# A change to a kernel

A Trainium2 kernel in raw Bass for eight cores. Each change is traced through the code before it is run; then its result is given, and at the end why.

## The inputs

From the reference program:

~~~python
kernel_name = 'mk_seq_postln_d1_jaxref_1024_f1c22a'
~~~

The reference program's inputs, by name, type and shape, before any split over the cores:

~~~text
L0_attn_src: float32 [2, 8192, 1024]
L0_attn_ln1_g: float32 [1024]
L0_attn_ln1_b: float32 [1024]
L0_attn_ln2_g: float32 [1024]
L0_attn_ln2_b: float32 [1024]
L0_attn_W1: float32 [1024, 4096]
L0_attn_b1: float32 [4096]
L0_attn_W2: float32 [4096, 1024]
L0_attn_b2: float32 [1024]
L0_ffn_Wg: float32 [8, 1024]
L0_ffn_bg: float32 [8]
L0_ffn_w1: float32 [8, 2048, 1024]
L0_ffn_w2: float32 [8, 1024, 1024]
~~~

## The kernel

This version passes the check below. Parts that the changes do not touch are left out, as marked.

~~~python
import numpy as np
import ml_dtypes
from contextlib import ExitStack
import concourse.bass as bass
import concourse.mybir as mybir
from concourse.bass_utils import run_bass_kernel_spmd
F32 = mybir.dt.float32
BF16 = mybir.dt.bfloat16
U32 = mybir.dt.uint32
I32 = mybir.dt.int32
AF = mybir.ActivationFunctionType
ALU = mybir.AluOpType
NCORE = 8
B = 2
SEQ = 8192
TOK = 2048
HALO = 256
HTOK = TOK + 2 * HALO
D = 1024
NT = 16
FC = 8
H = 16
NP = H // 2
DH = 64
VW = 2 * (DH + 1)
KT = 20
CH = 4
CT = 512
DFF = 4096
NE = 8
EPS = 1e-5
SHIFT = 80.0
CAP = 640
HALF = CAP // 2
NST = CAP // 128
FAR = 65536.0
OB = TOK - CAP
NPAIR = CH * NP
NPRO = 11
NW1 = 5
NW1E = 8
NOG = 16
NR = 18
RT = 10
SPILL = NT - RT
UNITS = (((3, 0, 4),), ((4, 0, 4),), ((1, 0, 2), (6, 2, 2)), ((2, 0, 3), (0, 0, 1)), ((7, 3, 1), (5, 1, 3)))
NU = len(UNITS)
WHERE = {}
for _u, _parts in enumerate(UNITS):
    _c = 0
    for _kt, _j0, _n in _parts:
        for _i in range(_n):
            WHERE[(_kt, _j0 + _i)] = (_u, _c)
            _c += 1
FFN0 = 64
FFN1 = FFN0 + 64 * CH
SLOTS = FFN1 + 18
def up_slot(c, m):
    return FFN0 + 64 * c + m
def down_slot(c, j, nb, q):
    return FFN0 + 64 * c + 32 + 8 * j + 4 * nb + q
def pair_slot(i):
    if i < NPRO:
        return NU * i
    c, p = divmod(i, NP)
    return FFN0 + 64 * (c - 1) + NU * (p - (NPRO - NP if c == 1 else 0))
SCORES = {pair_slot(i) + u: (i, u) for i in range(NPAIR) for u in range(NU)}
VALUES = {}
LAST_VALUES = []
for _i in range(NPAIR):
    _s = pair_slot(_i) + NU
    VALUES.update({_s: (_i, (0,)), _s + 1: (_i, (1, 2)), _s + 2: (_i, (3,))})
    LAST_VALUES.append(_s + 2)
TAKEN = {s + 1: i for i, s in enumerate(LAST_VALUES)}
def half_tile(c, d):
    return (d % 4, d // 4) if c == 0 else (d // 2, d % 2)
def halves_of(t):
    c, j = divmod(t, 4)
    return 5 + j if c == 0 else 8 * c + 2 * j + 2
# ... lines 80 to 82 left out
DIRECT = (0, 1, *range(NT - 4, NT))
NORM1 = [{_first[t] + s: t for t in range(NT)} for s in range(4)]
B2_ADD = {(_first[t] + 5 if t >= 4 else up_slot(0, 24 + 2 * t)): t for t in range(NT)}
CAST, TURN = [{_first[t] + s: t for t in range(NT)} for s in (5, 7)]
# ... lines 87 to 89 left out
TURNS = sorted([(s, 0, t) for s, t in TURN.items()] + [(s, 1, t) for s, t in UTURN.items()])
def turned_before(slot, kind):
    i = next(i for i, (s, q, _) in enumerate(TURNS) if s == slot and q == kind)
    return TURNS[i - 1][1:] if i else None
LOAD_K, LOAD_V = {}, {}
# ... lines 95 to 105 left out
TAKEN_LAST = LAST_VALUES[-1] + 2
# ... lines 107 to 112 left out
def taken_count(i):
    return i + 1 + min(max(i + 1 - 2 * NP, 0), NP)
class Core:
    def __init__(self):
# ... lines 117 to 138 left out
        self.xs = dt("xs", [NE * CAP, D], BF16, kind="Internal").ap()
        self.os = dt("os", [NE * CAP, D], BF16, kind="Internal").ap()
        self.xso = dt("xso", [NE * OB, D], BF16, kind="Internal").ap()
        self.oso = dt("oso", [NE * OB, D], BF16, kind="Internal").ap()
        self.us = dt("us", [SPILL * 128, D], F32, kind="Internal").ap()
        self.out = dt("out", [TOK, D], F32, kind="ExternalOutput").ap()
        self.last_row = {n: nc.gpsimd.to_reg(n) for n in (NE * CAP - 1, (NE - 1) * CAP - 1, (NE - 2) * CAP - 1, NE * OB - 1)}
# ... lines 146 to 148 left out
    def memory(self):
        nc = self.nc
        self.at = (nc.sbuf_base + 31) // 32 * 32
        def put(name, shape, dtype, at=None):
            size = 4 if dtype in (F32, U32, I32) else 2
            for n in shape[1:]:
                size *= n
            if at is None:
                at = self.at
                self.at += (size + 31) // 32 * 32
            return nc.alloc_sbuf_tensor_at(name, shape, dtype, offset=at)
# ... lines 160 to 188 left out
        self.warm = put("warm", [128, 1], F32)
        arena = self.at
        self.w2s = put("w2s", [128, 32, D], BF16)
        hid = self.at
        self.h = put("h", [128, 32, CT], BF16)
        ring = self.at
        self.w1s = put("w1s", [128, NW1, 1024], BF16)
        self.yt = put("yt", [128, FC, CT], BF16)
        self.e = put("e", [128, 8, 1024], BF16)
        self.kq = put("kq", [128, 2, 1024], BF16)
        self.vt = put("vt", [128, 2, 8 * VW], BF16)
        self.rows1 = put("rows1", [128, 2, D], F32)
        rows = self.at
        self.rows2 = put("rows2", [128, 2, D], F32)
        tiles = self.at
        self.x0s = put("x0s", [128, RT, D], F32)
        bf = self.at
        self.ub = put("ub", [128, 2, D], BF16)
        self.uT = put("uT", [128, D], BF16)
        self.yb = put("yb", [128, D], BF16)
        self.msk = put("msk", [128, 256], BF16)
        self.rz = put("rz", [128, 2, 8], F32)
        self.w1e = put("w1e", [128, NW1E, 1024], BF16, hid + 32768 + 2048 * NW1 + 8192)
        self.tmp = put("tmp", [128, 512], F32, bf + 6144)
        self.xr = put("xr", [128, 2, D], F32, rows - 8192)
        self.ep = put("ep", [128, 2 * NU, 1024], BF16, hid)
        self.kqp = put("kqp", [128, 4, 1024], BF16, hid + 2 * NU * 2048)
        self.tmpp = put("tmpp", [128, 512], F32, hid + 2 * NU * 2048 + 8192)
        self.vtp = put("vtp", [128, 3, 8 * VW], BF16, tiles + 8 * 4096)
        self.e1 = (put("e1a", [128, FC, 2048], BF16, ring), put("e1b", [128, FC, 2048], BF16, arena))
        self.e2 = (put("e2a", [128, FC, D], BF16, ring + 32768), put("e2b", [128, FC, D], BF16, arena + 32768))
        self.u4 = put("u4", [128, 4, D], F32, arena + 49152)
        self.u2 = put("u2", [128, 2, D], F32, rows)
        self.xrow = put("xrow", [128, 4, D], BF16, rows)
        self.og = put("og", [128, NOG, D], BF16, ring)
        self.sq = put("sq", [128, NT, D], BF16, arena)
        end = self.at
        self.at = hid
        self.xt = put("xt", [128, 2, FC, CAP], BF16)
        self.a = put("a", [128, FC, CAP], BF16)
        self.spl = put("spl", [128, 2, NT * 2], F32)
        self.wlast = put("wlast", [128, NT], F32)
        self.sort = put("sort", [128, 6, NT], F32)
        self.rowlast = put("rowlast", [128, NT], U32)
        self.var4 = put("var4", [128, 4], F32)
        self.shift = put("shift", [128, NT], F32)
        self.at = bf
        self.sg = put("sg", [128, 3, HALF], BF16)
        self.osb = put("osb", [128, 3, D], BF16)
        self.at = end
    def x(self, t):
        return self.x0s[:, t % RT, :]
    def added(self, t):
        i = DIRECT.index(t)
        return (self.x0s[:, 8 + t, :] if t < 2 else self.xr[:, t % 2, :]), 16 * (i // 2 + 1), i
    def u(self, t):
        return self.u4[:, t, :] if t < 4 else self.u2[:, t - 4, :] if t < SPILL else self.x(t)
    def exps(self, n):
        return (self.ep, n % (2 * NU), 2 * NU) if n < NU * NPRO else (self.e, n % 8, 8)
    def keys(self, i):
        if i < NPRO:
            return self.kqp, i % 4, self.d_k[i % 4], 16 * (i // 4 + 1)
        i -= NPRO
        return self.kq, i % 2, self.d_k[4 + i % 2], 16 * (i // 2 + 1)
    def values(self, i):
        if i < NPRO:
            return self.vtp, i % 3, self.d_v[i % 3], 16 * (i // 3 + 1)
        i -= NPRO
        return self.vt, i % 2, self.d_v[3 + i % 2], 16 * (i // 2 + 1)
    def w1(self, n):
        p = W1_AT[n][0]
        return self.w1s[:, p, :] if p < NW1 else self.w1e[:, p - NW1, :]
    def banks(self):
        nc = self.nc
        def banks(*wanted):
            with ExitStack() as ctx:
                return [ctx.enter_context(nc.psum_tensor(n, [128, c], d)) for n, c, d in wanted]
# ... lines 266 to 272 left out
        found = banks(*six, ("pob0", 512, F32), ("pob1", 512, F32))
        self.pgu, self.pob = [found[2 * i:2 * i + 2] for i in range(3)], found[6:8]
        self.px = banks(*[(n + "_x", c, d) for n, c, d in six], ("px0", 1024, BF16), ("px1", 1024, BF16))[6:8]
    def semaphores(self):
        sem = self.nc.alloc_semaphore
# ... lines 278 to 302 left out
        self.silued = sem("silued")
        self.out_left = sem("out_left")
        self.squared = sem("squared")
        self.done_scalar = sem("done_scalar")
# ... lines 307 to 309 left out
        self.scaled = sem("scaled")
        self.attended = sem("attended")
        self.sums1 = sem("sums1")
        self.spread1 = sem("spread1")
        self.mul1 = sem("mul1")
        self.y_done = sem("y_done")
        self.z_done = sem("z_done")
        self.sums2 = sem("sums2")
        self.spread2 = sem("spread2")
        self.mul2 = sem("mul2")
        self.add2 = sem("add2")
        self.x_added = sem("x_added")
        self.sums3 = sem("sums3")
        self.spread3 = sem("spread3")
        self.u_done = sem("u_done")
        self.zeroed = sem("zeroed")
        self.routed = sem("routed")
        self.counts = sem("counts")
        self.split = sem("split")
        self.turn_odd = sem("turn_odd")
        self.acted = sem("acted")
        self.out_right = sem("out_right")
        self.summed = sem("summed")
        self.total = sem("total")
        self.done_vector = sem("done_vector")
        self.var1, self.inv1 = sem("var1"), sem("inv1")
        self.var2, self.inv2 = sem("var2"), sem("inv2")
        self.var3, self.inv3 = sem("var3"), sem("inv3")
        self.scale_step = sem("scale_step")
        self.d_msk, self.d_idb, self.d_gc, self.d_back = sem("d_msk"), sem("d_idb"), sem("d_gc"), sem("d_back")
        self.d_small, self.d_wg, self.d_zero = sem("d_small"), sem("d_wg"), sem("d_zero")
        self.d_x = [sem(f"d_x{c}") for c in range(CH)]
        self.d_k = [sem(f"d_k{i}") for i in range(6)]
        self.d_v = [sem(f"d_v{i}") for i in range(5)]
        self.d_w2 = [[sem(f"d_w2{nb}{q}") for q in range(2)] for nb in range(2)]
        self.d_w1 = [sem(f"d_w1{i}") for i in range(NW1 + NW1E)]
        self.d_b2 = [sem(f"d_b2{i}") for i in range(4)]
        self.d_xa = [sem(f"d_xa{i}") for i in range(2)]
        self.d_xr = [sem(f"d_xr{i}") for i in range(2)]
        self.d_sp = [sem(f"d_sp{i}") for i in range(2)]
        self.d_scat = [[sem(f"d_sc{r}{k}") for k in range(2)] for r in range(2)]
        self.d_e = [[sem(f"d_e{b}_{g}") for g in range(FC // 2 + 1)] for b in range(2)]
        self.d_row = [sem(f"d_row{i}") for i in range(4)]
        self.d_os = [sem(f"d_os{i}") for i in range(3)]
        self.d_og = [sem(f"d_og{i}") for i in range(NOG // 2)]
        self.d_out = sem("d_out")
    def block(self, e, g):
        if g < FC:
            return self.e1[e % 2][:, g, :], bass.AP(
                self.w1tt.tensor, (e * FC + g) * 128 * 2048, [[2048, 128], [1, 2048]])
        g -= FC
        return self.e2[e % 2][:, 4 * g:4 * g + 4, :], bass.AP(
            self.w2r.tensor, e * 128 * 8192 + 4096 * g, [[8192, 128], [1024, 4], [1, 1024]])
def tensor_front(k):
    pe = k.nc.tensor
    for s in range(SLOTS):
        if s in SCORES:
            i, u = SCORES[s]
            n = NU * i + u
            kq, at, loaded, count = k.keys(i)
            if u == 0:
                pe.wait_ge(loaded, count)
            if i >= NPRO:
                ps = k.ps0
                pe.wait_ge(k.exped, n)
            else:
                ps = k.ps[n % 2]
                if n >= 2:
                    pe.wait_ge(k.exped, n - 1)
            col = 0
            for kt, j0, nb in UNITS[u]:
                for h in range(2):
                    r = slice(64 * h, 64 * h + 64)
                    ins = pe.matmul(ps[:, 512 * h + 128 * col:512 * h + 128 * (col + nb)],
                                    kq[r, at, 128 * kt:128 * kt + 128],
                                    kq[r, at, HALO + 128 * j0:HALO + 128 * (j0 + nb)], start=True, stop=True)
# ... lines 386 to 448 left out
        if t is not None:
            if t == 0:
                pe.wait_ge(k.d_idb, 16)
            pe.wait_ge(k.y_cast, t + 1)
            tensor_turn(k, pe, s, 0, k.yb[:]).then_inc(k.y_turned, 1)
# ... lines 454 to 477 left out
def tensor_turn(k, pe, slot, kind, rows):
    if before := turned_before(slot, kind):
        pe.wait_ge((k.y_ready, k.u_ready)[before[0]], before[1] + 1)
    for kc in range(FC):
        ins = pe.transpose(k.pyt[:, 128 * kc:128 * kc + 128], rows[:, 128 * kc:128 * kc + 128], k.idb[:])
    return ins
def tile_rows(st):
    return ((0, 2), (256, 2), (512, 1), (1, 2), (257, 2))[st]
def tile_cols(st):
    return (0, 128, None, HALF, HALF + 128)[st]
def table_tile(table, e, st):
    row, step = tile_rows(st)
    return bass.AP(table.tensor, (CAP * e + row) * D, [[step * D, 128], [1, D]])
def turned_cols(k, e, st):
    b, at = e % 2, tile_cols(st)
    if at is None:
        return ((k.xt[:, b, :, 256:HALF], 0, 2, 64), (k.xt[:, b, :, HALF + 256:CAP], 1, 2, 64))
    return ((k.xt[:, b, :, at:at + 128], 0, 1, 128),)
TURNED_AT = [{1: 3, 3: 4, **{5 + 2 * i: 5 + i for i in range(NST)}}]
TURNED_AT += [{2 + 3 * i: NST * e + NST + i for i in range(NST)} for e in range(1, NE - 1)] + [{}]
def wait_turned(k, engine, n):
    engine.wait_ge(k.turn_even, (n + 1) // 2)
    if n > 1:
        engine.wait_ge(k.turn_odd, n // 2)
def tensor_experts(k):
    pe = k.nc.tensor
# ... lines 504 to 508 left out
    for e in range(NE):
# ... lines 510 to 512 left out
        for h in range(2):
            if e == 0:
                wait_turned(k, pe, 5 if h else 3)
            elif h == 0:
                wait_turned(k, pe, NST * (e + 1))
            for g in range(FC):
                u = 16 * e + 8 * h + g
# ... lines 520 to 534 left out
                if u % 16 in TURNED_AT[e]:
                    if e:
                        pe.wait_ge(k.out_left, NST * e)
                        pe.wait_ge(k.out_right, NST * e)
                    tensor_rows(k, pe, TURNED_AT[e][u % 16])
        pe.reg_load(n_third, k.cnt8[0:1, 24 + e:25 + e])
        pe.move_shape([third], [[(1, n_third)]])
        for st in range(NST):
            n = NST * e + st
            if st == 0:
                pe.wait_ge(k.d_e[b][FC // 2], 32 * (e // 2 + 1))
                pe.wait_ge(k.acted, 16 * e + 8)
                if e + 1 < NE:
                    wait_turned(k, pe, NST * (e + 2))
            if st == 2:
                pe.wait_ge(k.acted, 16 * e + 16)
            for nb in range(2):
                if n:
                    pe.wait_ge(k.out_right if nb else k.out_left, n)
                for jc in range(FC):
                    w2 = k.e2[b][:, jc, 512 * nb:512 * nb + 512]
                    rows = k.a[:, jc, 128 * st:128 * st + 128]
                    if st == 2:
                        ins = pe.matmul(k.pob[nb][:].shape_from_register(third), rows, w2.shape_from_register(third),
                                        start=(jc == 0), stop=(jc == FC - 1))
                    else:
                        ins = pe.matmul(k.pob[nb][:], rows, w2, start=(jc == 0), stop=(jc == FC - 1))
                ins.then_inc(k.expert_out, 1)
def tensor_rows(k, pe, n):
    pe.wait_ge(k.d_row[n % 4], 16 * (n // 4 + 1))
    if n >= 2:
        pe.wait_ge(k.turn_odd if n % 2 else k.turn_even, n // 2)
    for kc in range(FC):
        ins = pe.transpose(k.px[n % 2][:, 128 * kc:128 * kc + 128], k.xrow[:, n % 4, 128 * kc:128 * kc + 128], k.idb[:])
    ins.then_inc(k.turned, 1)
def scalar_front(k):
    act = k.nc.scalar
    act.wait_ge(k.set, 1)
    for s in range(SLOTS):
        if FFN0 < s <= FFN1 and (s - 1 - FFN0) % 64 < 32:
# ... lines 575 to 578 left out
            act.wait_ge(k.upped, n + 1)
            act.activation(k.h[:, m, :], k.pr[m % 2][:], AF.Relu, bias=k.b1s[:, m:m + 1], scale=1.0
                           ).then_inc(k.hidden, 1)
        if s in SCORES:
# ... lines 583 to 590 left out
            else:
                if i >= 2:
                    act.wait_ge(k.valued, i - 1)
                ps = k.ps[n % 2]
            act.activation(e[:, place, :], ps[:], AF.Exp, bias=k.shiftc[:, 0:1], scale=1.0).then_inc(k.exped, 1)
        t = TURN.get(s - 1)
        if t is not None:
            act.wait_ge(k.y_turned, t + 1)
            act.activation(k.yt[:, :, 128 * (t % 4):128 * (t % 4) + 128],
                           bass.AP(k.pyt, 0, [[1024, 128], [128, FC], [1, 128]]), AF.Copy, bias=0.0, scale=1.0
                           ).then_inc(k.y_ready, 1)
        t = UTURN.get(s - 1)
        if t is not None:
            act.wait_ge(k.u_turned, t + 1)
            act.activation(k.uT[:], k.pyt[:], AF.Copy, bias=0.0, scale=1.0).then_inc(k.u_ready, 1)
        t = CAST.get(s)
        if t is not None:
            act.wait_ge(k.y_done, t + 1)
            if t:
                act.wait_ge(k.y_turned, t)
            act.activation(k.yb[:], k.x(t), AF.Copy, bias=0.0, scale=1.0).then_inc(k.y_cast, 1)
        t = UCAST.get(s)
        if t is not None:
            act.wait_ge(k.u_done, t + 1)
            if t == 1:
                act.wait_ge(k.d_zero, 64)
            if t >= 2:
                act.wait_ge(k.d_scat[t % 2][0], 16 * (t // 2))
                act.wait_ge(k.d_scat[t % 2][1], 16 * (t // 2))
                act.wait_ge(k.u_turned, t - 1)
            act.activation(k.ub[:, t % 2, :], k.x(t), AF.Copy, bias=0.0, scale=1.0).then_inc(k.u_cast, 1)
        t = RANK.get(s)
        if t is not None:
            act.wait_ge(k.routed, NR * t + 2)
            act.activation(k.wts[:, t, 1:2], k.v8[:, t % 2, 0:1], AF.Exp, bias=k.v8[:, t % 2, 1:2], scale=-1.0
                           ).then_inc(k.second_weight, 1)
def scalar_experts(k):
    act = k.nc.scalar
    act.activation(k.warm[:], k.shiftc[:], AF.Silu, bias=0.0, scale=1.0)
    scalar_rows(k, act, 0)
    scalar_rows(k, act, 2)
    for e in range(NE):
        for u in range(16 * e, 16 * e + 16):
            act.wait_ge(k.gated, u + 1)
            if u >= 3:
                act.wait_ge(k.acted, u - 2)
            act.activation(k.sg[:, u % 3, :], k.pgu[u % 3][0][:, 0:HALF], AF.Silu, bias=0.0, scale=1.0
                           ).then_inc(k.silued, 1)
            n = TURNED_AT[e].get(u % 16, 1)
            if n % 2 == 0:
                scalar_rows(k, act, n)
        for n in range(NST * e, NST * e + NST):
            act.wait_ge(k.expert_out, 2 * n + 1)
            if n >= 3:
                act.wait_ge(k.d_os[n % 3], 16 * (n // 3))
            act.activation(k.osb[:, n % 3, 0:512], k.pob[0][:], AF.Copy, bias=0.0, scale=1.0).then_inc(k.out_left, 1)
            if e == NE - 1:
                act.wait_ge(k.expert_out, 2 * n + 2)
                act.activation(k.osb[:, n % 3, 512:1024], k.pob[1][:], AF.Copy, bias=0.0, scale=1.0
                               ).then_inc(k.out_right, 1)
def scalar_rows(k, act, n):
    act.wait_ge(k.turned, n + 1)
    parts = turned_cols(k, *divmod(n, NST))
    for out, at, step, cols in parts:
        ins = act.activation(out, bass.AP(k.px[0], at, [[1024, 128], [128, FC], [step, cols]]), AF.Copy, bias=0.0, scale=1.0)
    ins.then_inc(k.turn_even, 1)
def vector_front(k):
    v = k.nc.vector
    v.memset(k.shiftc[:], -SHIFT).then_inc(k.set, 1)
    v.memset(k.ones[:], 1.0).then_inc(k.set, 1)
    v.memset(k.half[:], -0.5).then_inc(k.set, 1)
    v.memset(k.macc[:], 0.0).then_inc(k.set, 1)
    v.wait_ge(k.d_msk, 16)
    for s in range(SLOTS):
        if FFN0 < s <= FFN1 and (s - 1 - FFN0) % 64 >= 32 and (s - FFN0) % 4 == 0:
            c, d = (s - 1 - FFN0) // 64, ((s - 1 - FFN0) % 64 - 32) // 4
            j, nb = half_tile(c, d)
            t = 4 * c + j
            v.wait_ge(k.downed, 8 * c + d + 1)
            v.wait_ge(k.d_b2[t % 4], 16 * (t // 4 + 1))
            z = k.x0s[:, t % RT, 512 * nb:512 * nb + 512]
            v.tensor_add(z, z, k.pr[d % 2][:]).then_inc(k.z_done, 1)
        if s in TAKEN:
            vector_take(k, v, TAKEN[s])
        if s in SCORES:
            vector_mask(k, v, *SCORES[s])
        if s == up_slot(0, 31):
            v.memset(k.ub[:, 1, :], 0.0).then_inc(k.zeroed, 1)
# ... lines 679 to 683 left out
    v.tensor_copy(n, k.pl[0:1, 0:8]).then_inc(k.counts, 1)
    v.max(k.v8[0:1, 0, :], k.pl[0:1, 0:8]).then_inc(k.counts, 1)
    v.wait_ge(k.counts, 2)
    v.tensor_copy(k.cnt8[0:1, 8:9], k.v8[0:1, 0, 0:1]).then_inc(k.counts, 1)
    v.tensor_scalar(cols, n, 0.5, 0.75, ALU.mult, ALU.add).then_inc(k.counts, 1)
    v.tensor_scalar(third, n, -512.0, 512.0, ALU.add, ALU.mult).then_inc(k.counts, 1)
    v.wait_ge(k.counts, 5)
    v.tensor_scalar(k.cnt8[0:1, 24:32], third, 512.0, 1.0, ALU.min, ALU.max).then_inc(k.counts, 1)
    v.tensor_scalar(k.cnt8[0:1, 16:24], cols, float(HALF), 1.0, ALU.min, ALU.max).then_inc(k.counts, 1)
def vector_mask(k, v, i, u):
    n = NU * i + u
# ... lines 695 to 727 left out
def vector_norm1(k, v, s):
# ... lines 729 to 739 left out
    if t is not None:
        x = k.x(t)
        v.wait_ge(k.d_gc, 32)
        v.wait_ge(k.inv1, t + 1)
        v.scalar_tensor_tensor(x, x, k.stats[:, t, 0:1], k.rows1[:, 0, :], ALU.subtract, ALU.mult).then_inc(k.mul1, 1)
# ... lines 745 to 749 left out
def vector_norm2(k, v, s):
# ... lines 751 to 764 left out
    if t is not None:
        x = k.x(t)
        v.wait_ge(k.d_gc, 64)
        v.wait_ge(k.inv2, t + 1)
        v.scalar_tensor_tensor(x, x, k.stats[:, t, 0:1], k.rows2[:, 0, :], ALU.subtract, ALU.mult).then_inc(k.mul2, 1)
# ... lines 770 to 777 left out
        xr, count, _ = k.added(t)
# ... lines 779 to 799 left out
def vector_route(k, v, s):
    t = RANK.get(s)
    if t is not None:
# ... lines 803 to 807 left out
        v.wait_ge(k.routed, n + 1)
        v.max(k.v8[:, t % 2, :], lg).then_inc(k.routed, 1)
        v.wait_ge(k.routed, n + 2)
        v.max_index(k.i8[:], k.v8[:, t % 2, :], lg).then_inc(k.routed, 1)
# ... lines 812 to 845 left out
def vector_split(k, v):
# ... lines 847 to 856 left out
    v.wait_ge(k.split, 2)
    v.tensor_tensor(lo, half(1, 0), half(1, 1), ALU.min).then_inc(k.split, 1)
    v.tensor_tensor(hi, half(1, 0), half(1, 1), ALU.max).then_inc(k.split, 1)
    v.tensor_tensor(first, half(1, 0), half(1, 1), ALU.is_le).then_inc(k.split, 1)
    v.wait_ge(k.split, 5)
# ... lines 862 to 876 left out
    v.tensor_copy(col(k.rowi, 1), hi).then_inc(k.split, 1)
    v.tensor_tensor(half(0, 0), half(0, 0), half(0, 1), ALU.min).then_inc(k.split, 1)
    v.tensor_mul(w, w, first).then_inc(k.split, 1)
    v.wait_ge(k.split, 20)
    v.tensor_copy(k.rowlast[:], half(0, 0)).then_inc(k.split, 1)
    v.tensor_add(w, w, w1).then_inc(k.split, 1)
    v.tensor_add(first, w0, w1).then_inc(k.split, 1)
    v.wait_ge(k.split, 23)
    v.tensor_mul(w0, w, late).then_inc(k.split, 1)
    v.wait_ge(k.split, 24)
    v.tensor_sub(w1, first, w0).then_inc(k.split, 1)
def vector_experts(k):
    v = k.nc.vector
    vector_rows(k, v, 1)
    vector_split(k, v)
    row = 0
    for e in range(NE):
        for u in range(16 * e, 16 * e + 16):
            v.wait_ge(k.silued, u + 1)
            if e and u == 16 * e:
                v.wait_ge(k.expert_out, 2 * NST * e)
            h, g = divmod(u % 16, FC)
            for at, step, c0, c1 in ((384 if h else 0, 1, 0, 256), (256 + h, 2, 256, HALF)):
                ins = v.tensor_mul(bass.AP(k.a, CAP * g + at, [[FC * CAP, 128], [step, c1 - c0]]),
                                   k.sg[:, u % 3, c0:c1], k.pgu[u % 3][1][:, c0:c1])
            ins.then_inc(k.acted, 1)
            n = TURNED_AT[e].get(u % 16, 0)
            if n % 2:
                vector_rows(k, v, n)
            if e == NE - 1:
                vector_sum(k, v, row)
                row += 1
        if e < NE - 1:
            for n in range(NST * e, NST * e + NST):
                v.wait_ge(k.expert_out, 2 * n + 2)
                if n >= 3:
                    v.wait_ge(k.d_os[n % 3], 16 * (n // 3))
                v.tensor_copy(k.osb[:, n % 3, 512:1024], k.pob[1][:]).then_inc(k.out_right, 1)
                if e == NE - 2 and n > NST * e:
                    for i in range(2):
                        vector_sum(k, v, row)
                        row += 1
    while row < 2 * NT:
        vector_sum(k, v, row)
        row += 1
    for g, (t0, t1) in enumerate(GROUPS):
        for t in range(t0, t1):
            x = k.u(t)
            v.wait_ge(k.d_og[t // 2], 96)
            v.scalar_tensor_tensor(x, k.og[:, t, :], k.wlast[:, t:t + 1], x, ALU.mult, ALU.add,
                                   accum_out=k.stats[:, t, 0:1]).then_inc(k.total, 1)
            for q in FINISHED.get(t, ()):
                vector_finish(k, v, q)
def vector_rows(k, v, n):
    v.wait_ge(k.turned, n + 1)
    parts = turned_cols(k, *divmod(n, NST))
    for out, at, step, cols in parts:
        ins = v.tensor_copy(out, bass.AP(k.px[1], at, [[1024, 128], [128, FC], [step, cols]]))
    ins.then_inc(k.turn_odd, 1)
def vector_sum(k, v, i):
    q, t = divmod(i, NT)
    x = k.u(t)
    if i in (0, 4):
        v.wait_ge(k.d_back, 16 * (SPILL if i else 4))
    v.wait_ge(k.d_og[i // 2 % 8], 32 * (i // 16 + 1))
    if q:
        v.wait_ge(k.summed, t + 1)
    v.scalar_tensor_tensor(x, k.og[:, i % NOG, :], k.wmain[:, t, q:q + 1], x, ALU.mult, ALU.add).then_inc(k.summed, 1)
def vector_finish(k, v, t):
    if t in BY_VECTOR:
        x = k.u(t)
        v.wait_ge(k.scale_step, 4 * group_of(t) + 4)
        v.tensor_scalar(x, x, k.inv[:, t:t + 1], k.shift[:, t:t + 1], ALU.mult, ALU.add).then_inc(k.done_vector, 1)
GROUPS = ((0, 4), (4, 8), (8, 12), (12, 14), (14, 16))
def group_of(t):
    return next(g for g, (t0, t1) in enumerate(GROUPS) if t0 <= t < t1)
FINISHED = {6: (0, 1), 7: (2, 3), 10: (4, 5), 11: (6, 7), 14: (8, 9), 15: (10, 11, 12, 13, 14, 15)}
BY_VECTOR = (1, 2, 3, 5, 7, 9, 10, 11, 13, 15)
BY_SCALAR = (0, 4, 6, 8, 12, 14)
def scalar_end(k):
    act = k.nc.scalar
    for g, (t0, t1) in enumerate(GROUPS):
        for t in range(t0, t1):
            act.wait_ge(k.total, t + 1)
            act.activation(k.sq[:, t, :], k.u(t), AF.Square, bias=k.stats[:, t, 0:1], scale=-float(D),
                           accum_out=k.stats[:, t, 1:2]).then_inc(k.squared, 1)
            for q in FINISHED.get(t, ()):
                scalar_finish(k, act, q)
def scalar_finish(k, act, t):
    if t in BY_SCALAR:
        x = k.u(t)
        act.wait_ge(k.scale_step, 4 * group_of(t) + 4)
        act.activation(x, x, AF.Identity, bias=k.shift[:, t:t + 1], scale=k.inv[:, t:t + 1]).then_inc(k.done_scalar, 1)
def gpsimd_front(k):
    g = k.nc.gpsimd
# ... lines 972 to 976 left out
    for s in range(SLOTS):
# ... lines 978 to 1024 left out
        if s == _second[NT - 1] + _late[4] + 1:
            g.wait_ge(k.x_added, len(DIRECT))
            load_block(k, g, 0, FC + 1)
        t = B2_ADD.get(s)
# ... lines 1029 to 1059 left out
def gpsimd_inverse(k, g, t, at, var, inv):
    va = k.var[:, at + t % 2:at + t % 2 + 1]
    g.tensor_scalar_add(va, k.stats[:, t, 1:2], EPS).then_inc(var, 1)
    g.wait_ge(var, t + 1)
    g.tensor_tensor(k.inv[:, t:t + 1], va, k.half[:, 0:1], ALU.pow).then_inc(inv, 1)
def load_k(k, g, i):
    c, p = divmod(i, NP)
    kq, at, loaded, _ = k.keys(i)
    g.dma_start(out=kq[:, at, :], in_=bass.AP(
        k.x0f.tensor, 128 * p * HTOK + CT * c, [[HTOK, 128], [1, 2 * CT]])).then_inc(loaded, 16)
def load_v(k, g, i):
    c, p = divmod(i, NP)
    vt, at, loaded, _ = k.values(i)
    g.dma_start(out=vt[:, at, :], in_=bass.AP(
        k.x0v.tensor, p * 128 * KT * VW + 4 * c * VW, [[KT * VW, 128], [1, 8 * VW]])).then_inc(loaded, 16)
def load_w1(k, g, n):
    g.dma_start(out=k.w1(n), in_=bass.AP(
        k.W1p.tensor, (n % 32) * 128 * 1024, [[1024, 128], [1, 1024]])).then_inc(k.d_w1[W1_AT[n][0]], 16)
def load_block(k, g, e, b):
    out, in_ = k.block(e, b)
    g.dma_start(out=out, in_=in_).then_inc(k.d_e[e % 2][b // 2], 16)
def scatter(k, g, table, rows, data, last):
    return g.indirect_dma_start(out=table, out_offset=bass.IndirectOffsetOnAxis(ap=rows, axis=0), in_=data,
                                in_offset=None, bounds_check=k.last_row[last], oob_is_err=False)
def gather(k, g, out, table, rows, last):
    return g.indirect_dma_start(out=out, out_offset=None, in_=table,
                                in_offset=bass.IndirectOffsetOnAxis(ap=rows, axis=0),
                                bounds_check=k.last_row[last], oob_is_err=False)
def gpsimd_experts(k):
    g = k.nc.gpsimd
    for st in range(4):
        g.wait_ge(k.d_row[st], 16)
    for b in range(FC + 2):
        load_block(k, g, 1, b)
    for e in range(NE):
        if e == NE - 1:
            gpsimd_sums(k, g)
        if e == 1:
            for t in range(4):
                g.dma_start(out=k.u(t), in_=spilled(k, t)).then_inc(k.d_back, 16)
        if e == NE - 2:
            g.wait_ge(k.turned, NST * NE)
            for t in range(4, SPILL):
                g.dma_start(out=k.u(t), in_=spilled(k, t)).then_inc(k.d_back, 16)
        if e + 2 < NE:
            for b in range(FC + 2):
                if b < FC:
                    g.wait_ge(k.gated, 16 * e + 9 + b)
                if b == FC:
                    g.wait_ge(k.expert_out, 2 * NST * (e + 1))
                load_block(k, g, e + 2, b)
    for q in range(3):
        g.wait_ge(k.d_os[q], 16 * len(range(q, NST * NE, 3)))
    for i, (t0, t1) in enumerate(GROUPS):
        for t in range(*((0, 9), (9, 13), (13, NT))[i] if i < 3 else (0, 0)):
            g.wait_ge(k.summed, NT + t + 1)
            gather_last(k, g, t)
        gpsimd_scales(k, g, i, t0, t1)
def gpsimd_sums(k, g):
    g.wait_ge(k.split, 25)
    g.wait_ge(k.gated, 16 * (NE - 1))
    for i in range(2 * NT):
        q, t = divmod(i, NT)
        if t == 0:
            for d in range(3):
                g.wait_ge(k.d_os[d], 16 * len(range(d, NST * (NE - 2 + q), 3)))
        if q:
            g.wait_ge(k.summed, t + 1)
        n = (NE - 2 + q) * CAP
        gather(k, g, k.og[:, i % NOG, :], k.os[0:n, :], k.rowi[:, t, q:q + 1], n - 1).then_inc(k.d_og[i // 2 % 8], 16)
def gather_last(k, g, t):
    gather(k, g, k.og[:, t, :], k.os, k.rowlast[:, t:t + 1], NE * CAP - 1).then_inc(k.d_og[t // 2], 16)
def gpsimd_scales(k, g, i, t0, t1):
    n = t1 - t0
    col = lambda at: bass.AP(k.stats, 2 * t0 + at, [[2 * NT, 128], [2, n]])
    g.wait_ge(k.squared, t1)
    g.tensor_scalar(k.var4[:, 0:n], col(1), 1.0 / D ** 3, EPS, ALU.mult, ALU.add).then_inc(k.scale_step, 1)
    g.tensor_scalar_mul(k.shift[:, t0:t1], col(0), -1.0 / D).then_inc(k.scale_step, 1)
    g.wait_ge(k.scale_step, 4 * i + 1)
    g.tensor_tensor(k.inv[:, t0:t1], k.var4[:, 0:n], k.half[:, 0:n], ALU.pow).then_inc(k.scale_step, 1)
    g.wait_ge(k.scale_step, 4 * i + 3)
    g.tensor_mul(k.shift[:, t0:t1], k.shift[:, t0:t1], k.inv[:, t0:t1]).then_inc(k.scale_step, 1)
def sync_front(k):
    sp = k.nc.sync
    row = lambda src: bass.AP(src.tensor, 0, [[0, 128], [1, D]])
    sp.dma_start(out=k.msk[:], in_=k.mski).then_inc(k.d_msk, 16)
    for t in range(4):
        load_x(k, sp, t)
    sp.dma_start(out=k.idb[:], in_=k.idbi).then_inc(k.d_idb, 16)
    sp.dma_start(out=k.rows1[:, 0, :], in_=row(k.g1)).then_inc(k.d_gc, 16)
    sp.dma_start(out=k.rows1[:, 1, :], in_=row(k.c1)).then_inc(k.d_gc, 16)
    sp.dma_start(out=k.b1s[:], in_=k.b1).then_inc(k.d_small, 16)
    sp.dma_start(out=k.tri[:], in_=k.trii).then_inc(k.d_small, 16)
    sp.dma_start(out=k.rt8[:], in_=bass.AP(k.rtab.tensor, 0, [[0, 128], [8, 3], [1, 8]])).then_inc(k.d_small, 16)
    sp.dma_start(out=k.bgr[:], in_=bass.AP(k.bgi.tensor, 0, [[0, 128], [1, NE]])).then_inc(k.d_small, 16)
    for s in range(SLOTS):
# ... lines 1156 to 1163 left out
        if s == up_slot(0, 31):
            sp.wait_ge(k.d_gc, 32)
            sp.dma_start(out=k.rows2[:, 0, :], in_=row(k.g2)).then_inc(k.d_gc, 16)
            sp.dma_start(out=k.rows2[:, 1, :], in_=row(k.c2)).then_inc(k.d_gc, 16)
        if s == up_slot(0, 40):
            sp.wait_ge(k.zeroed, 1)
# ... lines 1170 to 1172 left out
        t = UNIT.get(s - 1)
        if t is not None and t < SPILL:
            sp.wait_ge(k.u_done, t + 1)
            sp.dma_start(out=spilled(k, t), in_=k.x(t)).then_inc(k.d_sp[t % 2], 16)
        t = UNIT.get(s - 4)
        if t is not None and t < SPILL:
            sp.wait_ge(k.d_sp[t % 2], 16 * (t // 2 + 1))
            sp.wait_ge(k.u_cast, t + 1)
# ... lines 1181 to 1185 left out
        t = XADD.get(s - 1)
        if t in DIRECT:
            if t < 2:
                sp.wait_ge(k.x_added, t + 1)
                load_x(k, sp, t + 8)
            elif t < NT - 2:
                sp.wait_ge(k.x_added, t - NT + 7)
                load_xr(k, sp, t + 2)
def load_xr(k, sp, t):
    sp.dma_start(out=k.added(t)[0], in_=bass.AP(k.x0.tensor, 128 * t * D, [[D, 128], [1, D]])
                 ).then_inc(k.d_xr[t % 2], 16)
def spilled(k, t):
    return bass.AP(k.us.tensor, 128 * t * D, [[D, 128], [1, D]])
def load_x(k, sp, t):
    sp.dma_start(out=k.x(t), in_=bass.AP(k.x0.tensor, 128 * t * D, [[D, 128], [1, D]])
                 ).then_inc(k.d_x[t // 4], 16)
def sync_experts(k):
    sp = k.nc.sync
    for r in range(2):
        for q in range(2):
            sp.wait_ge(k.d_scat[r][q], 16 * (NT // 2))
    for n in range(4):
        sync_rows(k, sp, n)
    for e in range(NE):
        for n in range(NST * (e + 1) + 4 if e else 4, min(NST * (e + 2) + 4, NST * NE)):
            sync_rows(k, sp, n)
        for n in range(NST * e, NST * e + NST):
            sp.wait_ge(k.out_left, n + 1)
            sp.wait_ge(k.out_right, n + 1)
            sp.dma_start(out=table_tile(k.os, e, n % NST), in_=k.osb[:, n % 3, :]).then_inc(k.d_os[n % 3], 16)
def sync_rows(k, sp, n):
    if n >= 4:
        sp.wait_ge(k.turned, n - 3)
    sp.dma_start(out=k.xrow[:, n % 4, :], in_=table_tile(k.xs, *divmod(n, NST))).then_inc(k.d_row[n % 4], 16)
def sync_end(k):
    sp = k.nc.sync
    for t in range(NT):
        if t in BY_VECTOR:
            sp.wait_ge(k.done_vector, BY_VECTOR.index(t) + 1)
        else:
            sp.wait_ge(k.done_scalar, BY_SCALAR.index(t) + 1)
        sp.dma_start(out=bass.AP(k.out.tensor, 128 * t * D, [[D, 128], [1, D]]), in_=k.u(t)
                     ).then_inc(k.d_out, 16)
    sp.wait_ge(k.d_out, 16 * NT)
def meet(k):
    k.nc.all_engine_barrier(sems_to_clear=range(k.ovT.num, k.ov_read.num + 1))
def over_tables_vector(k):
    v, o = k.nc.vector, k.ovs
    flat = lambda x: bass.AP(x, 0, [[NT * 2, 128], [1, NT * 2]])
    f = o[:, 0, :]
    v.memset(k.xt[:, 0, 0, 0:CAP], 0.0).then_inc(k.ovV, 1)
    v.memset(k.xt[:, 0, 1, 0:CAP], 0.0).then_inc(k.ovV, 1)
    v.tensor_single_scalar(f, flat(k.row), 0.5 * FAR, ALU.is_ge).then_inc(k.ovV, 1)
    v.wait_ge(k.ovV, 3)
    v.scalar_tensor_tensor(o[:, 1, :], f, -FAR, flat(k.row), ALU.mult, ALU.add).then_inc(k.ovV, 1)
    v.wait_ge(k.ovV, 4)
    v.scalar_tensor_tensor(o[:, 1, :], flat(k.ek), float(OB - CAP), o[:, 1, :], ALU.mult, ALU.add).then_inc(k.ovV, 1)
    v.tensor_scalar(o[:, 2, :], f, -FAR, FAR - CAP, ALU.mult, ALU.add).then_inc(k.ovV, 1)
    v.wait_ge(k.ovV, 6)
# ... lines 1245 to 1248 left out
    for t in range(NT):
        if t >= 3:
            v.wait_ge(k.ov_scattered, 32 * (t - 2))
        if t == 0:
            v.wait_ge(k.ov_read, 16 * SPILL)
        v.tensor_copy(k.osb[:, t % 3, :], k.u(t)).then_inc(k.ovV, 1)
def over_tables_sync(k):
    sp = k.nc.sync
    for t in range(SPILL):
        sp.dma_start(out=k.u(t), in_=spilled(k, t)).then_inc(k.ov_read, 16)
    sp.wait_ge(k.ovV, 2)
    for n in range(2 * NE):
        if n >= 4:
            sp.wait_ge(k.ovq[n % 4], 16 * (n // 4))
        table = (k.xso, k.oso)[n // NE]
        sp.dma_start(out=bass.AP(table.tensor, n % NE * OB * D, [[11 * D, 128], [D, 11], [1, D]]),
                     in_=bass.AP(k.xt, 0, [[2 * FC * CAP, 128], [0, 11], [1, D]])).then_inc(k.ovq[n % 4], 16)
def over_tables_gpsimd(k):
    g = k.nc.gpsimd
    for q in k.ovq:
        g.wait_ge(q, 64)
    for t in range(NT):
        g.wait_ge(k.ovV, 10 + t)
        for q in range(2):
            if t or q:
                g.wait_ge(k.ov_scattered, 32 * t + 16 * q)
            scatter(k, g, k.xso, k.ovi[:, 2 * t + q:2 * t + q + 1], k.osb[:, t % 3, :], NE * OB - 1
                    ).then_inc(k.ov_scattered, 16)
    g.wait_ge(k.ov_scattered, 32 * NT)
def over_expert(k, e, r):
    nc = k.nc
    n_rows = min(CAP, TOK - CAP * r)
    halves = 2 if n_rows > HALF else 1
    n = n_rows // halves
# ... lines 1283 to 1290 left out
def over_expert_gpsimd(k, e):
    for b in range(FC + 2):
        out, in_ = k.block(e, b)
        k.nc.gpsimd.dma_start(out=out, in_=in_).then_inc(k.ov_weights, 16)
def over_expert_sync(k, base, n_rows, units, tiles):
    sp = k.nc.sync
    sp.dma_start_transpose(out=k.xt[:, 0, :, 0:n_rows], in_=bass.AP(k.xso.tensor, base * D, [[D, n_rows], [1, D]])
                           ).then_inc(k.ovq[0], 16)
    for st in range(tiles):
        sp.wait_ge(k.ovS, units + st + 1)
        sp.wait_ge(k.ovV, units + st + 1)
        sp.dma_start(out=bass.AP(k.oso.tensor, (base + 128 * st) * D, [[D, 128], [1, D]]), in_=k.osb[:, st % 3, :]
                     ).then_inc(k.ovq[1 + st % 3], 16)
    for q in range(min(tiles, 3)):
        sp.wait_ge(k.ovq[1 + q], 16 * len(range(q, tiles, 3)))
def over_expert_tensor(k, e, r, n, units, tiles):
    pe, b = k.nc.tensor, e % 2
# ... lines 1308 to 1320 left out
    for st in range(tiles):
# ... lines 1322 to 1324 left out
        for nb in range(2):
            for jc in range(FC):
                ins = pe.matmul(k.pob[nb][:], k.a[:, jc, 128 * st:128 * st + 128],
                                k.e2[b][:, jc, 512 * nb:512 * nb + 512], start=(jc == 0), stop=(jc == FC - 1))
        ins.then_inc(k.ovT, 1)
def over_expert_scalar(k, n, units, tiles):
    act = k.nc.scalar
    for u in range(units):
        act.wait_ge(k.ovT, u + 1)
        if u >= 3:
            act.wait_ge(k.ovV, u - 2)
        act.activation(k.sg[:, u % 3, 0:n], k.pgu[u % 3][0][:, 0:n], AF.Silu, bias=0.0, scale=1.0).then_inc(k.ovS, 1)
    for st in range(tiles):
        act.wait_ge(k.ovT, units + st + 1)
        if st >= 3:
            act.wait_ge(k.ovq[1 + st % 3], 16 * (st // 3))
        act.activation(k.osb[:, st % 3, 0:512], k.pob[0][:], AF.Copy, bias=0.0, scale=1.0).then_inc(k.ovS, 1)
def over_expert_vector(k, n, units, tiles):
    v = k.nc.vector
    for u in range(units):
        h, g = divmod(u, FC)
        v.wait_ge(k.ovS, u + 1)
        v.tensor_mul(k.a[:, g, n * h:n * h + n], k.sg[:, u % 3, 0:n], k.pgu[u % 3][1][:, 0:n]).then_inc(k.ovV, 1)
    for st in range(tiles):
        v.wait_ge(k.ovT, units + st + 1)
        if st >= 3:
            v.wait_ge(k.ovq[1 + st % 3], 16 * (st // 3))
        v.tensor_copy(k.osb[:, st % 3, 512:1024], k.pob[1][:]).then_inc(k.ovV, 1)
def over_sums_vector(k):
    v, o = k.nc.vector, k.ovs
    for i in range(2 * NT):
        t, q = divmod(i, 2)
        v.memset(k.osb[:, q, :], 0.0).then_inc(k.ovV, 1)
        v.wait_ge(k.ov_gathered, 16 * i + 16)
        v.scalar_tensor_tensor(k.u(t), k.osb[:, q, :], o[:, 2, i:i + 1], k.u(t), ALU.mult, ALU.add
                               ).then_inc(k.ovV, 1)
        v.wait_ge(k.ovV, 2 * i + 2)
def over_sums_sync(k):
    sp = k.nc.sync
    sp.wait_ge(k.ovV, 4 * SPILL)
    for t in range(SPILL):
        sp.dma_start(out=spilled(k, t), in_=k.u(t)).then_inc(k.ovq[0], 16)
    sp.wait_ge(k.ovq[0], 16 * SPILL)
def over_sums_gpsimd(k):
    g = k.nc.gpsimd
    for i in range(2 * NT):
        if i:
            g.wait_ge(k.ov_gathered, 16 * i)
        g.wait_ge(k.ovV, 2 * i + 1)
        gather(k, g, k.osb[:, i % 2, :], k.oso, k.ovi[:, i:i + 1], NE * OB - 1).then_inc(k.ov_gathered, 16)
    for b in range(FC + 2):
        out, in_ = k.block(0, b)
        g.dma_start(out=out, in_=in_).then_inc(k.ov_back, 16)
    g.wait_ge(k.ov_back, 16 * (FC + 2))
# ... lines 1379 to 1434 left out
def _core_inputs(core, inputs, shared=None):
# ... lines 1436 to 1440 left out
    x0 = np.zeros((HTOK, D), dtype=np.float32)
    s0, s1 = max(lo, 0), min(lo + HTOK, SEQ)
    x0[s0 - lo:s1 - lo] = np.asarray(src[b], dtype=np.float32)[s0:s1]
    ok = ((np.arange(HTOK) + lo >= 0) & (np.arange(HTOK) + lo < SEQ)).astype(np.float32)
# ... lines 1445 to 1473 left out
_CACHE = {}
def _get_nc():
    if "nc" not in _CACHE:
        _CACHE["nc"] = build()
    return _CACHE["nc"]
def run_cores(inputs):
    nc = _get_nc()
    shared = _prep_shared(inputs)
    in_maps = [_core_inputs(c, inputs, shared) for c in range(NCORE)]
    return run_bass_kernel_spmd(nc, in_maps, core_ids=list(range(NCORE)))
def kernel(**inputs):
    res = run_cores(inputs)
    out = np.zeros((B, SEQ, D), dtype=np.float32)
    for c in range(NCORE):
        b, p = c // 4, c % 4
        out[b, TOK * p:TOK * (p + 1)] = res.results[c]["out"]
    return out
~~~

## The check

Each version is built for the chip and then run in the instruction-level simulator with its race detector on. The run must end, and the outputs must be finite and agree with the reference within bounds. A version can fail by a data race, a semaphore race, a deadlock, NaN or inf, wrong values, a read of memory that it has not written, or a refusal by the build. The simulator fills memory that was never written with NaN and refuses most reads of bytes that still belong to an earlier tile. The race detector takes semaphore waits and drains, with what follows from them, as order. Queue order serves between TensorE's matmuls and transposes, except in the row-tile case below; on another engine it does not order a compute instruction's write after an earlier compute instruction's read, whatever the distance. It also counts as data races, when nothing orders them, two engines on one PSUM bank and 32-partition quadrant, reads included; two matmuls from different row tiles of one tiling mode into one bank and quadrant; and two Pool instructions in which different Q7 cores both read or both write the same 16 partitions, the cores being counted from each operand's start partition. A wait on an engine's compute instruction covers its earlier compute instructions. Most reads of SBUF or PSUM bytes last written under another tensor's name are refused, padding included.

## Change 1, to the kernel above

~~~diff
--- before.py
+++ after.py
@@ -40,6 +40,8 @@
 NW1 = 5
 NW1E = 8
 NOG = 16
+NOA = 6
+NSA = NST * (NE - 2)
 NR = 18
 RT = 10
 SPILL = NT - RT
@@ -219,6 +221,7 @@
         self.e2 = (put("e2a", [128, FC, D], BF16, ring + 32768), put("e2b", [128, FC, D], BF16, arena + 32768))
         self.u4 = put("u4", [128, 4, D], F32, arena + 49152)
         self.u2 = put("u2", [128, 2, D], F32, rows)
+        self.osa = put("osa", [128, NOA, D], BF16, arena + 49152)
         self.xrow = put("xrow", [128, 4, D], BF16, rows)
         self.og = put("og", [128, NOG, D], BF16, ring)
         self.sq = put("sq", [128, NT, D], BF16, arena)
@@ -350,9 +353,20 @@
         self.d_scat = [[sem(f"d_sc{r}{k}") for k in range(2)] for r in range(2)]
         self.d_e = [[sem(f"d_e{b}_{g}") for g in range(FC // 2 + 1)] for b in range(2)]
         self.d_row = [sem(f"d_row{i}") for i in range(4)]
-        self.d_os = [sem(f"d_os{i}") for i in range(3)]
+        self.d_os = [sem(f"d_os{i}") for i in range(NOA)]
         self.d_og = [sem(f"d_og{i}") for i in range(NOG // 2)]
         self.d_out = sem("d_out")
+    def output(self, n):
+        if n < NSA:
+            return self.osa[:, n % NOA, :], self.d_os[n % NOA], 16 * (n // NOA)
+        n -= NSA
+        return self.osb[:, n % 3, :], self.d_os[n % 3], 16 * (NSA // NOA + n // 3) if n >= 3 else 0
+    def stored(self, engine, n):
+        last = [len(range(q, min(n, NSA), NOA)) for q in range(NOA)]
+        for q in range(3):
+            last[q] += len(range(q, max(n - NSA, 0), 3))
+        for q in range(NOA):
+            engine.wait_ge(self.d_os[q], 16 * last[q])
     def block(self, e, g):
         if g < FC:
             return self.e1[e % 2][:, g, :], bass.AP(
@@ -641,12 +655,13 @@
                 scalar_rows(k, act, n)
         for n in range(NST * e, NST * e + NST):
             act.wait_ge(k.expert_out, 2 * n + 1)
-            if n >= 3:
-                act.wait_ge(k.d_os[n % 3], 16 * (n // 3))
-            act.activation(k.osb[:, n % 3, 0:512], k.pob[0][:], AF.Copy, bias=0.0, scale=1.0).then_inc(k.out_left, 1)
+            out, store, free = k.output(n)
+            if free:
+                act.wait_ge(store, free)
+            act.activation(out[:, 0:512], k.pob[0][:], AF.Copy, bias=0.0, scale=1.0).then_inc(k.out_left, 1)
             if e == NE - 1:
                 act.wait_ge(k.expert_out, 2 * n + 2)
-                act.activation(k.osb[:, n % 3, 512:1024], k.pob[1][:], AF.Copy, bias=0.0, scale=1.0
+                act.activation(out[:, 512:1024], k.pob[1][:], AF.Copy, bias=0.0, scale=1.0
                                ).then_inc(k.out_right, 1)
 def scalar_rows(k, act, n):
     act.wait_ge(k.turned, n + 1)
@@ -909,9 +924,10 @@
         if e < NE - 1:
             for n in range(NST * e, NST * e + NST):
                 v.wait_ge(k.expert_out, 2 * n + 2)
-                if n >= 3:
-                    v.wait_ge(k.d_os[n % 3], 16 * (n // 3))
-                v.tensor_copy(k.osb[:, n % 3, 512:1024], k.pob[1][:]).then_inc(k.out_right, 1)
+                out, store, free = k.output(n)
+                if free:
+                    v.wait_ge(store, free)
+                v.tensor_copy(out[:, 512:1024], k.pob[1][:]).then_inc(k.out_right, 1)
                 if e == NE - 2 and n > NST * e:
                     for i in range(2):
                         vector_sum(k, v, row)
@@ -1094,10 +1110,10 @@
     for e in range(NE):
         if e == NE - 1:
             gpsimd_sums(k, g)
-        if e == 1:
+        if e == NE - 2:
+            k.stored(g, NSA)
             for t in range(4):
                 g.dma_start(out=k.u(t), in_=spilled(k, t)).then_inc(k.d_back, 16)
-        if e == NE - 2:
             g.wait_ge(k.turned, NST * NE)
             for t in range(4, SPILL):
                 g.dma_start(out=k.u(t), in_=spilled(k, t)).then_inc(k.d_back, 16)
@@ -1108,8 +1124,7 @@
                 if b == FC:
                     g.wait_ge(k.expert_out, 2 * NST * (e + 1))
                 load_block(k, g, e + 2, b)
-    for q in range(3):
-        g.wait_ge(k.d_os[q], 16 * len(range(q, NST * NE, 3)))
+    k.stored(g, NST * NE)
     for i, (t0, t1) in enumerate(GROUPS):
         for t in range(*((0, 9), (9, 13), (13, NT))[i] if i < 3 else (0, 0)):
             g.wait_ge(k.summed, NT + t + 1)
@@ -1121,8 +1136,7 @@
     for i in range(2 * NT):
         q, t = divmod(i, NT)
         if t == 0:
-            for d in range(3):
-                g.wait_ge(k.d_os[d], 16 * len(range(d, NST * (NE - 2 + q), 3)))
+            k.stored(g, NST * (NE - 2 + q))
         if q:
             g.wait_ge(k.summed, t + 1)
         n = (NE - 2 + q) * CAP
@@ -1212,7 +1226,8 @@
         for n in range(NST * e, NST * e + NST):
             sp.wait_ge(k.out_left, n + 1)
             sp.wait_ge(k.out_right, n + 1)
-            sp.dma_start(out=table_tile(k.os, e, n % NST), in_=k.osb[:, n % 3, :]).then_inc(k.d_os[n % 3], 16)
+            out, store, _ = k.output(n)
+            sp.dma_start(out=table_tile(k.os, e, n % NST), in_=out).then_inc(store, 16)
 def sync_rows(k, sp, n):
     if n >= 4:
         sp.wait_ge(k.turned, n - 3)
~~~

### Trace

1. The diff, in order.
 - Constants: NOA = 6, and NSA = NST * (NE - 2) = 5 * 6 = 30.
 - `memory`: `osa`, [128, 6, 1024] BF16 at arena + 49152.
 - `semaphores`: `d_os` grows from 3 to 6.
 - New `output(n)` gives buffer, semaphore and reuse count. New `stored(engine, n)` waits for the first n stores.
 - `scalar_experts`, `vector_experts`: the two output halves go to `output(n)`.
 - `gpsimd_experts`: the reload of u(0..3) moves from e == 1 to e == 6, behind `k.stored(g, NSA)`; the final wait becomes `stored(g, 40)`.
 - `gpsimd_sums`: its waits become `stored(g, 30)` and `stored(g, 35)`.
 - `sync_experts`: the store reads `output(n)`.

2. Bytes of `osa`. Size 6 * 1024 * 2 = 12288, so arena + 49152 to 61440. `e1b` is 8 * 2048 * 2 = 32768 bytes from arena; `e2b` is 16384 bytes from arena + 32768 and ends at 49152. `sq` ends at 32768. `w2s` spans arena to 65536, and `hid` starts there. The overlaps are therefore `w2s` and `u4` rows 0, 1 and 2. The address is explicit, so `self.at` does not grow.

3. Can an `osa` write meet a late use of `w2s`? The first writers are `act.wait_ge(k.expert_out, 1)` and `v.wait_ge(k.expert_out, 2)`. Those increments come from expert matmuls, after all front matmuls on TensorE, and a wait on an instruction covers its earlier ones. The loads of `w2s` were awaited before those matmuls could use them (lines left out). Both halves are written before the store: out_left covers 0:512, out_right 512:1024, and the store waits for n + 1 of each. Every byte it reads has been written under `osa`.

4. Counts for n < 30. n = 0 to 5 give free 0. n = 6: slot 0, wait d_os[0] >= 16, which is store 0. n = 17: slot 5, wait 32, after stores 5 and 11. n = 29: slot 5, wait 64, after 5, 11, 17 and 23. Each slot gets five stores, so each semaphore reaches 80.

5. Counts for n >= 30, with m = n - 30. m = 0, 1, 2: `osb` slots 0 to 2, no wait. m = 3: d_os[0] >= 16 * (5 + 1) = 96, that is the five `osa` stores and store 30. m = 9: d_os[0] >= 128, after stores 30, 33 and 36. Precedence in `16 * (...) if n >= 3 else 0` gives the whole product or 0, as needed.
 Is the unwaited first use of `osb` safe? Its bytes, bf + 1920 to 8064, were `ub`, `uT`, `yb` and `tmp`. The scatter reads of `ub` end before `sync_rows`, since SP waits on every d_scat; the rows feed turned and so the experts. ACT, Vector and TensorE uses precede expert_out in the same chain.

6. `stored`. n = 30: all six at 80. n = 35: m counts 2, 2, 1 give 112, 112, 96, 80, 80, 80. n = 40: counts 4, 3, 3 give 144, 128, 128, 80, 80, 80. These equal the totals, so no wait is unreachable.

7. Reload against `osa`. Pool waits for 80 on all six before it issues u(0..3), and every `osa` slot is read for the last time by stores 24 to 29. No write to `osa` follows n = 29. The writers are covered too, because each store waited on them. The later `vector_sum` reads u(t) behind `v.wait_ge(k.d_back, 64)` and then 160, so those bytes are then last written under `u4`.

8. Does sharing d_os[0] between two buffers leave a wait ambiguous? Store 24 (`osa`) and store 30 (`osb`) both increment d_os[0]. ACT and Vector take free = 0 at n = 30, so nothing waits for store 24 before store 30 is issued. Pool's `wait_ge(d_os[0], 80)` counts on store 24. On silicon the Trainium skill's DMA page says two DMAs in flight on one semaphore can fill a count before the earlier has landed, and completion is not FIFO. The same holds for 25/31 and 26/32.
 How near are the two? Store 24 is issued after the first output tile of expert 5. Store 30 needs four more tiles of expert 5 and all 16 units of expert 6, with no semaphore among them that covers store 24. Pool reaches the wait after `expert_out` 60, before expert 6's outputs in ordinary timing.

9. Does the check count that sharing? A comparable wait in unchanged lines is telling as evidence about the detector: `d_back` takes four reloads from Pool, later six more with only `turned` waited between, and Vector waits for 64. The six are unordered after the four by any semaphore, on one issuing queue, in the version that passes. Stores 24 and 30 likewise share one issuing queue, SP, and their increments are issued in program order. This suggests increments of one queue are treated as ordered. It does not settle step 8, which stays the open risk.

10. Deadlock. Pool at e = 6 has already issued blocks up to 7, in the e = 5 trip. `stored(g, 30)` needs only outputs 0 to 29 from experts 0 to 5. Then turned >= 40 comes at unit 14 of expert 6, whose weights were issued in trip e = 4. SP before stores 25 to 29 loads rows 34 to 38, waiting turned up to 35, which expert 5 reaches in its units. Before store 30 it waits turned 36, met at unit 2 of expert 6. Vector's first `vector_sum` comes at n = 31; it needs `d_back` 64 and a gather. The gather needs `stored(30)` and gated >= 112, that is experts 0 to 6. No cycle appears.

11. Gathers. q = 0 reads table rows of experts 0 to 5 after `stored(30)`; q = 1 after `stored(35)`; the last gathers after `stored(40)`. DRAM order holds with those counts.

12. The overflow path uses u(0..3) and `osb`; `meet` is a barrier, but its placement in `overflow` and `build` is left out. It hands expert 0's weights back to `e1a` and `e2a`, so by the printed lines it comes before the expert work.

13. Operands: ACT and Vector copy from PSUM to BF16 SBUF and SP moves SBUF to DRAM, all as before except the address. Three extra semaphores are added; the full list is left out.

14. Weighing. No certain fault was found: counts, aliasing and progress agree. The riskiest new access is the reload of u(0..2) over `osa`, closed by `k.stored(g, NSA)`. The one doubt is whether its count of 80 on d_os[0..2] is seen as meetable by stores 30 to 32; if so the failure would be a semaphore race. The `d_back` evidence tips the forecast to a pass.

Verdict before the run: it passes the check (chance of passing: 60 in 100).

### Result

The version failed with a semaphore race.

~~~text
SemaphoreRace: DVE (I-23441) waits for semaphore $174 d_back >= 64, which can be met by Pool (I-23766) (incremented it to 16), Pool (I-23767) (incremented it to 32), Pool (I-23768) (incremented it to 48), Pool (I-23769) (incremented it to 64) and also by Pool (I-23768) (incremented it to 48), Pool (I-23769) (incremented it to 64), Pool (I-23771) (incremented it to 80), Pool (I-23772) (incremented it to 96): on hardware the wait may pass after either.
~~~

## Trying a fix

Vector's first vector_sum waits d_back >= 64 for the reloads of u(0) to u(3), Pool I-23766 to I-23769. Pool then issues six more on d_back. At e == 6 only the turned wait separates them, so I-23768, I-23769, I-23771 and I-23772 also supply 64. Before the change the four were issued at e == 1, with expert 3's blocks behind them; TensorE awaited those blocks before turned reached 40. Moving the reload removed that order. The six need to follow the four's completion: a Pool wait between them supplies it without another semaphore. Similarly, stores 30 to 32 share d_os[0..2] with stores counted by Pool's wait for 80; their order rests on row loads issued in between, so SP should wait directly before store 30.

~~~diff
--- before.py
+++ after.py
@@ -1116,4 +1116,5 @@
                 g.dma_start(out=k.u(t), in_=spilled(k, t)).then_inc(k.d_back, 16)
             g.wait_ge(k.turned, NST * NE)
+            g.wait_ge(k.d_back, 64)
             for t in range(4, SPILL):
                 g.dma_start(out=k.u(t), in_=spilled(k, t)).then_inc(k.d_back, 16)
@@ -1225,4 +1226,6 @@
             sync_rows(k, sp, n)
         for n in range(NST * e, NST * e + NST):
+            if n == NSA:
+                k.stored(sp, NSA)
             sp.wait_ge(k.out_left, n + 1)
             sp.wait_ge(k.out_right, n + 1)
~~~

The fifth to tenth reloads now follow all four increments counted by Vector's 64, and its later 160 counts all ten. SP similarly completes stores 0 to 29 before store 30. Both new waits cover DMAs already issued by the waiting engine, so neither should deadlock; the six d_os counts are 80 then. No semaphore or memory is added. The remaining risk is another race in osa or in left-out code, which the first message may have hidden. Chance of passing: 87 in 100.

The patched version passed the check.

The run confirms that the two waits together pass the check; the version was not run on a chip. The `d_back` wait cures the fault for the check and gives up overlap between the reload groups. The SP wait, untested alone, likely adds order that row load 39 already gave. The try's "six more" and "all ten" are false: `SPILL` is 6, so two more follow, the fifth and sixth reloads (not "fifth to tenth"), and the later wait is for 96, not "160".

## Why change 1 failed

An increment that a wait did not count is safe when ordered after the wait, or after the increments it counted. Expert 3's block loads gave the second order before.

The Trainium skill's DMA page warns that when two DMAs in flight share a semaphore, the later one can fill the count of a wait meant for the earlier one. Here, however, u(0)'s read also waits for `d_og[0] >= 32`, gathers issued later. By that page all 16 SWDGE engines post, each after its earlier writes, so the data should have landed.

On a chip. Only the checker objects to this; by the code and the pages no harm to the result on a chip follows (not run).

The trace in hindsight. Step 9 went wrong. It counted six later reloads where `SPILL` leaves two, said that they were "unordered after the four by any semaphore" in the passing kernel and took that as leave for sharing a count. It skipped the block loads and `gated` waits of trips 1 to 5. Listing Pool's instructions between the two groups, before and after the move, would have shown the lost order. Step 7 also accepted 64 "and then 160" without asking which increments make 64; the second count is 16 * `SPILL` = 96.

Step 8 feared the wrong semaphore. It also misplaced store 24, which is the last tile of expert 4, so all five tiles of expert 5 lie between it and store 30. SP issues row load 39 after store 29, and TensorE waits for it at unit 14 of expert 6, before output 30. "No semaphore among them that covers store 24" therefore overlooks `d_row`: by queue order and that wait, stores 24 to 26 come before 30 to 32. The patched version adds a direct SP wait there, so its pass does not test this order alone.

To carry over. When a group of DMAs is moved next to another group on the same semaphore, list the waits and DMAs that used to separate them, with the waits on those DMAs. Then ask whether a wait for the first group's count can be met by increments of the second. It cannot if those are ordered after that wait or after the increments it counts.
